# A change to a kernel

A Trainium2 kernel in Tile for eight cores. Each change is traced through the code before it is run; then its result is given, and at the end why.

## The inputs

From the reference program:

~~~python
kernel_name = 'mk_xattn_seq_d2_seqx_r2_ea539b'
~~~

The reference program's inputs, by name, type and shape, before any split over the cores:

~~~text
x: bfloat16 [4, 1024, 512]
ctx_768: bfloat16 [4, 1024, 384]
L0_xattn_Wq: bfloat16 [512, 1024]
L0_xattn_Wk: bfloat16 [384, 1024]
L0_xattn_Wv: bfloat16 [384, 1024]
L0_xattn_Wo: bfloat16 [1024, 512]
L0_xattn_bo: bfloat16 [512]
L0_xattn_gamma: bfloat16 [512]
L0_xattn_beta: bfloat16 [512]
L1_xattn_norm_w: bfloat16 [512]
L1_xattn_wq: bfloat16 [512, 512]
L1_xattn_wkv: bfloat16 [384, 1024]
L1_xattn_wout: bfloat16 [512, 512]
~~~

## The kernel

This version passes the check below. Lines that stand in the diff are not repeated here, as marked.

~~~python
# ... lines 1 to 3 stand in the diff
from concourse import bass, mybir
from concourse.libnrt import PhysicalAddress, logical_to_physical_core_id
from concourse.kernels.custom_comms.operand import get_peer_info
F32 = mybir.dt.float32
BF = mybir.dt.bfloat16
ALU = mybir.AluOpType
ACTF = mybir.ActivationFunctionType
AX = mybir.AxisListType
ET = mybir.EngineType
P = 128
SHIFT = 30.0
GROUPS = [list(range(8))]
def input_shard_spec():
    return {
        "x": (("core_a", "core_b"), "hbm", None),
        "ctx_768": (("core_a", "core_b"), "hbm", None),
    }
def _rope_tables():
    inv_freq = 1.0 / 10000.0 ** (np.arange(0, 32, 2, dtype=np.float32) / 32)
# ... lines 23 to 29 stand in the diff
    return get_peer_info(arm.pa, PhysicalAddress.from_phys(phys, node_id=arm.node_id_4))
def kernel(tc, ins, outs):
    nc = tc.nc
    out = outs[0]
    pid = nc.sync.partition_id()
    half = pid % 2
# ... lines 36 to 87 stand in the diff
        nc.sync.dma_start(w1o_sb[:], ins["L1_xattn_wout"].rearrange("(k p) n -> p k n", p=P))
# ... lines 89 to 109 stand in the diff
            return t[g][:, KN:KN + VN].rearrange("p (k h d) -> p k h d", k=4, d=65)
        def v1_ap(t):
            return t[:, K1N:K1N + V1N].rearrange("p (k h d) -> p k h d", k=4, d=33)
# ... lines 113 to 122 stand in the diff
        xh = sb.tile([P, 4, 512], BF, name="xh", tag="xh")
        for b in range(2):
            for n in (2 * b, 2 * b + 1):
                nc.vector.bn_stats(st[:, n, :], x_sb[:, n, :])
                nc.vector.bn_aggr(mv[:, n, :], st[:, n, :])
            sl = slice(2 * b, 2 * b + 2)
            nc.vector.tensor_scalar(rstd[:, sl], mv[:, sl, 1], 1e-5, None, ALU.add)
            nc.gpsimd.tensor_tensor(rstd[:, sl], rstd[:, sl], mhalf[:, 0:2], ALU.pow)
            for n in (2 * b, 2 * b + 1):
# ... lines 132 to 191 stand in the diff
            nc.vector.scalar_tensor_tensor(x1[:, q, :], ps[:], 0.125, x1[:, q, :], ALU.mult, ALU.add)
            nc.vector.bn_stats(rst[:, q, :], x1[:, q, :])
            nc.vector.bn_aggr(rmv[:, q, :], rst[:, q, :])
            nc.vector.scalar_tensor_tensor(rr[:, q:q + 1], rmv[:, q, 0:1], rmv[:, q, 0:1], rmv[:, q, 1:2],
                                           ALU.mult, ALU.add)
            nc.vector.tensor_scalar(rr[:, q:q + 1], rr[:, q:q + 1], 1e-5, None, ALU.add)
# ... lines 198 to 204 stand in the diff
                                        xn[:, 2 * b + n, k * P:(k + 1) * P], ident[:])
            nc.vector.tensor_copy(xnT[:, :, b * 256:(b + 1) * 256], ps[:].rearrange("p (k c) -> p k c", k=4))
        def rope_norm(ps, tab, writes, qscale):
            raw = wk2.tile([P, 512], BF, name="raw", tag="raw")
            t1 = wk2.tile([P, 512], BF, name="t1", tag="t1")
            t2 = wk2.tile([P, 512], BF, name="t2", tag="t2")
# ... lines 211 to 217 stand in the diff
            nsb = tab[:, 2, :].unsqueeze(1).broadcast_to([P, 16, 16])
            psb = tab[:, 3, :].unsqueeze(1).broadcast_to([P, 16, 16])
            nc.vector.tensor_tensor(t1[:].rearrange("p (h d) -> p h d", d=32),
                                    raw[:].rearrange("p (h d) -> p h d", d=32), cosb, ALU.mult)
            nc.vector.tensor_tensor(o4[:, :, 0, :], r4[:, :, 1, :], nsb, ALU.mult)
            nc.vector.tensor_tensor(o4[:, :, 1, :], r4[:, :, 0, :], psb, ALU.mult)
            nc.vector.tensor_tensor(t1[:], t1[:], t2[:], ALU.add)
            nc.vector.tensor_tensor(t2[:], t1[:], t1[:], ALU.mult)
            nc.vector.tensor_reduce(ss[:], t2[:].rearrange("p (h d) -> p h d", d=32), AX.X, ALU.add)
            nc.vector.tensor_scalar(ss[:], ss[:], 1e-24, qscale, ALU.max, ALU.mult)
# ... lines 228 to 259 stand in the diff
            def wr(t1, rnb):
                for par in range(2):
                    nc.vector.tensor_tensor(
                        q1t[:, q, par, :].rearrange("p (h a d) -> p h a d", a=2, d=32)[:, :, par, :],
# ... lines 264 to 300 stand in the diff
                cc.wait_inc(cc.sems[0], inc, acquire=[ev[:]])
            nc.sync.dma_start(o5[:, q, :, :].rearrange("r p d -> p r d"), ev[:])
        def pair_send(pieces, name):
            with tc.collective(replica_groups=GROUPS, shared_outs=[d[:] for d, _ in pieces],
                               sems=len(pieces), stream=name) as cc:
                for arm in tc.SwitchCoreId([ET.Pool], n=128):
                    pr = _peer(arm, (arm.logical % 8) ^ 1)
                    for (d, s), sem in zip(pieces, cc.sems):
                        cc.remote_dma(d[:], s[:], remote_sem=sem, pid=pr.peer_pid, routing_id=pr.peer_routing_id,
                                      dma_engine_mask=pr.peer_dma_mask)
                        cc.wait_inc(sem, bin(pr.peer_dma_mask).count("1"), acquire=[d[:]])
        chunks = []
        for p in range(8):
            for kp in range(2):
                chunks.append(("A", 0, p, kp))
        for p in range(8):
            for kp in range(2, 4):
                chunks.append(("B", 0, p, kp))
# ... lines 319 to 328 stand in the diff
            return (KVo, kt) if kt < 4 else (KVr, kt - 4)
        def S(i):
            kind, b, u, kk = chunks[i]
            s = psS.tile([P, 2, 512], F32, name="S", tag="S")
            if kind != "D":
                for j in range(2):
                    T, kt = src0(2 * kk + j)
                    for h in range(2):
                        r = slice(64 * h, 64 * h + 64)
                        nc.tensor.matmul(s[:, h, j * 256:(j + 1) * 256],
                                         lhsT=kt_ap(T, u // 4, u % 4)[r, kt * P:(kt + 1) * P],
                                         rhs=QT[r, u, b * 256:(b + 1) * 256], start=True, stop=True,
                                         skip_group_check=True)
            else:
# ... lines 343 to 350 stand in the diff
            pt = pP.tile([P, 2, 512], BF, name="Pt", tag="Pt")
            nc.scalar.activation(pt[:], st_S.pop(i)[:], ACTF.Exp, bias=(0.0 if kind == "D" else -SHIFT))
            st_P[i] = pt
        def A(i):
            kind, b, u, kk = chunks[i]
            pt = st_P.pop(i)
            if kind != "D":
                first, last = kk == (2 if kind == "B" else 0), kk == (1 if kind == "A" else 3)
                if first:
                    acc[0] = psA.tile([P, 512], F32, name="acc", tag="acc")
                a = acc[0]
                for j in range(2):
                    T, kt = src0(2 * kk + j)
                    for h in range(2):
                        for q in range(2):
                            o = (h * 2 + q) * 65
                            nc.tensor.matmul(a[:, o:o + 65],
                                             lhsT=pt[:, h, j * 256 + q * P:j * 256 + (q + 1) * P],
                                             rhs=v_ap(T, u // 4)[:, kt, 2 * (u % 4) + h, :],
                                             start=(first and j == 0 and h == 0 and q == 0),
                                             stop=(last and j == 1), skip_group_check=True)
                if last:
                    if kind == "A":
                        nc.vector.tensor_copy(part[:, u, :], a[:, 0:260])
                        return
                    tot = wk2.tile([P, 260], F32, name="tot", tag="tot")
                    if kind == "B":
                        nc.vector.tensor_tensor(tot[:], a[:, 0:260], part[:, u, :], ALU.add)
                    else:
                        nc.vector.tensor_copy(tot[:], a[:, 0:260])
                    tv = tot[:].rearrange("p (h q d) -> p h q d", h=2, d=65)
                    dsl = D0[:, 2 * u:2 * u + 2, 2 * b:2 * b + 2]
                    rc = wk2.tile([P, 2, 2], F32, name="rc", tag="rc")
                    nc.vector.tensor_copy(dsl, tv[:, :, :, 64])
                    nc.vector.reciprocal(rc[:], dsl)
                    nc.vector.tensor_tensor(
                        O[:, 2 * b:2 * b + 2, u * P:(u + 1) * P].rearrange("p q (h d) -> p h q d", h=2),
                        tv[:, :, :, 0:64], rc[:].unsqueeze(3).broadcast_to([P, 2, 2, 64]), ALU.mult)
            else:
                if kk == 0:
# ... lines 391 to 494 stand in the diff
~~~

## The check

Each version is built for the chip and then run in the instruction-level simulator with its race detector on. The run must end, and the outputs must be finite and agree with the reference within bounds. A version can fail by a data race, a semaphore race, a deadlock, NaN or inf, wrong values, a read of memory that it has not written, or a refusal by the build. The simulator fills memory that was never written with NaN and refuses most reads of bytes that still belong to an earlier tile. Tile gives a tile its slot at its first write; tiles of one tag take their slots in the order in which the code first writes them, while other ready work may be reordered; a deadlock over slots is found when the kernel is built.

## Change 1, to the kernel above

~~~diff
--- before.py
+++ after.py
@@ -1,3 +1,4 @@
+import ml_dtypes
 import numpy as np
 from collections import deque
 from contextlib import ExitStack
@@ -23,7 +24,7 @@
     t = np.arange(1024, dtype=np.float32)
     fr = np.einsum("i,j->ij", t, inv_freq).astype(np.float32)
     c, s = np.cos(fr), np.sin(fr)
-    return np.ascontiguousarray(np.concatenate([c, c, -s, s], axis=-1).astype(np.float32))
+    return np.ascontiguousarray(np.concatenate([c, c, -s, s], axis=-1).astype(ml_dtypes.bfloat16))
 def _peer(arm, rank):
     base = arm.logical - arm.logical % 8
     phys = logical_to_physical_core_id(base + rank, arm.node_id_4)
@@ -36,52 +37,52 @@
     x_d = ins["x"].rearrange("a t d -> (a t) d")
     ctx_d = ins["ctx_768"].rearrange("a t d -> (a t) d")
     rope = nc.inline_tensor(_rope_tables(), name="rope_tab")
-    ident_d = nc.inline_tensor(np.eye(128, dtype=np.float32), name="ident_tab")
+    ident_d = nc.inline_tensor(np.eye(128).astype(ml_dtypes.bfloat16), name="ident_tab")
     with ExitStack() as es:
         sb = es.enter_context(tc.tile_pool(name="sb", bufs=1))
         wk2 = es.enter_context(tc.tile_pool(name="wk2", bufs=2))
         pP = es.enter_context(tc.tile_pool(name="pP", bufs=6))
         psS = es.enter_context(tc.psum_pool(name="psS", bufs=3))
-        psA = es.enter_context(tc.psum_pool(name="psA", bufs=1))
-        psM = es.enter_context(tc.psum_pool(name="psM", bufs=1))
+        psA = es.enter_context(tc.psum_pool(name="psA", bufs=2))
         mhalf = sb.tile([P, 16], F32, name="mhalf")
         nc.gpsimd.memset(mhalf[:], -0.5)
         ident = sb.tile([P, P], BF, name="ident")
-        nc.gpsimd.dma_start(ident[:], ident_d[:, :])
         gam = sb.tile([P, 4], F32, name="gam")
         bet = sb.tile([P, 4], F32, name="bet")
         nw = sb.tile([P, 4], F32, name="nw")
         bo = sb.tile([P, 512], BF, name="bo")
         x_sb = sb.tile([P, 4, 512], BF, name="x_sb")
         ctx_sb = sb.tile([P, 4, 384], BF, name="ctx_sb")
-        x_r = x_d[:, :].rearrange("(n p) d -> p n d", p=P)
-        nc.sync.dma_start(x_sb[:, 0:2, :], x_r[:, 0:2, :])
-        nc.scalar.dma_start(ctx_sb[:], ctx_d[:, :].rearrange("(n p) d -> p n d", p=P))
         wk_sb = sb.tile([P, 3, 1024], BF, name="wk_sb")
-        wq_sb = sb.tile([P, 4, 1024], BF, name="wq_sb")
+        wq_sb = sb.tile([P, 4, 1024], BF, name="wq_sb", tag="wq")
         wv_sb = sb.tile([P, 3, 1024], BF, name="wv_sb")
         wo_sb = sb.tile([P, 8, 512], BF, name="wo_sb")
         w1q_sb = sb.tile([P, 4, 512], BF, name="w1q_sb")
         w1kv_sb = sb.tile([P, 3, 1024], BF, name="w1kv_sb")
         w1o_sb = sb.tile([P, 4, 512], BF, name="w1o_sb")
+        rtab = sb.tile([P, 4, 4, 16], BF, name="rtab")
+        x_r = x_d[:, :].rearrange("(n p) d -> p n d", p=P)
+        ctx_r = ctx_d[:, :].rearrange("(n p) d -> p n d", p=P)
         wk_r = ins["L0_xattn_Wk"].rearrange("(k p) n -> p k n", p=P)
         wq_r = ins["L0_xattn_Wq"].rearrange("(k p) n -> p k n", p=P)
         wv_r = ins["L0_xattn_Wv"].rearrange("(k p) n -> p k n", p=P)
-        nc.sync.dma_start(wk_sb[:, :, 0:512], wk_r[:, :, 0:512])
-        nc.scalar.dma_start(wq_sb[:, :, 0:512], wq_r[:, :, 0:512])
+        nc.sync.dma_start(x_sb[:, 0:2, :], x_r[:, 0:2, :])
+        nc.scalar.dma_start(ident[:], ident_d[:, :])
+        nc.scalar.dma_start(ctx_sb[:], ctx_r)
         with nc.allow_non_contiguous_dma(reason="small"):
             nc.gpsimd.dma_start(gam[:], ins["L0_xattn_gamma"].rearrange("(k p) -> p k", p=P))
             nc.gpsimd.dma_start(bet[:], ins["L0_xattn_beta"].rearrange("(k p) -> p k", p=P))
             nc.gpsimd.dma_start(nw[:], ins["L1_xattn_norm_w"].rearrange("(k p) -> p k", p=P))
-        nc.gpsimd.dma_start(bo[:], ins["L0_xattn_bo"].rearrange("(o n) -> o n", o=1).broadcast_to([P, 512]))
+        nc.sync.dma_start(wk_sb[:, :, 0:256], wk_r[:, :, 0:256])
+        nc.scalar.dma_start(wq_sb[:, :, 0:256], wq_r[:, :, 0:256])
         nc.sync.dma_start(wv_sb[:, :, 0:512], wv_r[:, :, 0:512])
+        nc.sync.dma_start(wk_sb[:, :, 256:1024], wk_r[:, :, 256:1024])
+        nc.sync.dma_start(wq_sb[:, :, 256:1024], wq_r[:, :, 256:1024])
         nc.sync.dma_start(x_sb[:, 2:4, :], x_r[:, 2:4, :])
-        nc.sync.dma_start(wk_sb[:, :, 512:1024], wk_r[:, :, 512:1024])
-        nc.sync.dma_start(wq_sb[:, :, 512:1024], wq_r[:, :, 512:1024])
         nc.sync.dma_start(wv_sb[:, :, 512:1024], wv_r[:, :, 512:1024])
-        rtab = sb.tile([P, 4, 4, 16], BF, name="rtab")
-        rtab_f = sb.tile([P, 4, 64], F32, name="rtab_f")
-        nc.sync.dma_start(rtab_f[:], rope[bass.ds(half * 512, 512), :].rearrange("(n p) c -> p n c", p=P))
+        nc.sync.dma_start(bo[:], ins["L0_xattn_bo"].rearrange("(o n) -> o n", o=1).broadcast_to([P, 512]))
+        nc.sync.dma_start(rtab[:].rearrange("p n a b -> p n (a b)"),
+                          rope[bass.ds(half * 512, 512), :].rearrange("(n p) c -> p n c", p=P))
         nc.sync.dma_start(w1kv_sb[:], ins["L1_xattn_wkv"].rearrange("(k p) n -> p k n", p=P))
         nc.sync.dma_start(wo_sb[:], ins["L0_xattn_Wo"].rearrange("(k p) n -> p k n", p=P))
         nc.sync.dma_start(w1q_sb[:], ins["L1_xattn_wq"].rearrange("(k p) n -> p k n", p=P))
@@ -89,21 +90,21 @@
         KN, VN = 4 * 512, 4 * 8 * 65
         ctxT = sb.tile([P, 3, 512], BF, name="ctxT")
         hT = sb.tile([P, 4, 512], BF, name="hT", tag="hT")
-        KVo = [sb.tile([P, KN + VN], BF, name=f"KVo{g}", tag=f"big{g}") for g in range(2)]
-        KVr = [sb.tile([P, KN + VN], BF, name=f"KVr{g}", tag=f"big{2 + g}") for g in range(2)]
+        KVo = [sb.tile([P, KN + VN], BF, name=f"KVo{g}") for g in range(2)]
+        KVr = [sb.tile([P, KN + VN], BF, name=f"KVr{g}") for g in range(2)]
         QT = sb.tile([P, 8, 512], BF, name="QT")
-        part = sb.tile([P, 8, 260], F32, name="part")
-        O = sb.tile([P, 4, 1024], BF, name="O")
-        OT = sb.tile([P, 8, 512], BF, name="OT")
+        part = sb.tile([P, 8, 260], F32, name="part", tag="part")
+        O = sb.tile([P, 4, 1024], BF, name="O", tag="O")
+        OT = sb.tile([P, 8, 512], BF, name="OT", tag="OT")
         x1 = sb.tile([P, 4, 512], F32, name="x1")
         K1N, V1N = 4 * 512, 4 * 16 * 33
         KV1o = sb.tile([P, K1N + V1N], BF, name="KV1o")
         KV1r = sb.tile([P, K1N + V1N], BF, name="KV1r")
-        Q1z = sb.tile([P, 2, 4, 2, 256], BF, name="Q1z")
+        Q1z = sb.tile([P, 4, 4, 2, 128], BF, name="Q1z")
         q1t = sb.tile([P, 4, 2, 512], BF, name="q1t")
         k1n = sb.tile([P, 4, 512], BF, name="k1n")
         D0 = sb.tile([P, 16, 4], F32, name="D0")
-        D1 = sb.tile([P, 16, 4], F32, name="D1")
+        D1 = sb.tile([P, 4, 16], F32, name="D1")
         def kt_ap(t, g, p4):
             return t[g][:, p4 * 512:(p4 + 1) * 512]
         def v_ap(t, g):
@@ -113,10 +114,13 @@
         for g in range(2):
             nc.vector.memset(v_ap(KVo, g)[:, :, :, 64:65], 1.0)
         nc.vector.memset(v1_ap(KV1o)[:, :, :, 32:33], 1.0)
-        def misc(name, shape, dt):
-            return psM.tile(shape, dt, name=name, tag="misc")
-        def pro(name, shape, dt):
+        def ring(name, shape, dt):
             return psS.tile(shape, dt, name=name, tag="S")
+        def ecopy(eng, dst, src):
+            if eng == "a":
+                nc.scalar.copy(dst, src)
+            else:
+                nc.vector.tensor_copy(dst, src)
         st = sb.tile([P, 4, 6], F32, name="st")
         mv = sb.tile([P, 4, 2], F32, name="mv")
         rstd = sb.tile([P, 4], F32, name="rstd")
@@ -132,60 +136,67 @@
                 nc.vector.tensor_scalar(xh[:, n, :], x_sb[:, n, :], mv[:, n, 0:1], rstd[:, n:n + 1],
                                         ALU.subtract, ALU.mult)
         nc.gpsimd.memset(q1t[:], 0.0)
-        nc.gpsimd.tensor_copy(rtab[:].rearrange("p n a b -> p n (a b)"), rtab_f[:])
         for n in range(4):
             nc.gpsimd.tensor_tensor(x1[:, n, :], x_sb[:, n, :], bo[:], ALU.add)
-        def t_ctx(al, ks):
-            ps = al("tp", [P, 1024], BF)
-            for i, k in enumerate(ks):
+        def t_ctx():
+            ps = ring("tp", [P, 2048], BF)
+            for k in range(3):
                 for n in range(4):
-                    nc.tensor.transpose(ps[:, (i * 4 + n) * P:(i * 4 + n + 1) * P],
+                    nc.tensor.transpose(ps[:, (k * 4 + n) * P:(k * 4 + n + 1) * P],
                                         ctx_sb[:, n, k * P:(k + 1) * P], ident[:])
-            w = len(ks) * 512
-            nc.vector.tensor_copy(ctxT[:, ks[0]:ks[-1] + 1, :].rearrange("p k c -> p (k c)"), ps[:, 0:w])
-        def t_h(al, b):
-            ps = al("tp", [P, 1024], BF)
+            nc.scalar.copy(ctxT[:, 0:2, :].rearrange("p k c -> p (k c)"), ps[:, 0:1024])
+            nc.vector.tensor_copy(ctxT[:, 2, :], ps[:, 1024:1536])
+        def t_h(b, acts):
+            ps = ring("tp", [P, 1024], BF)
             for k in range(4):
                 for n in range(2):
                     nc.tensor.transpose(ps[:, (k * 2 + n) * P:(k * 2 + n + 1) * P],
                                         xh[:, 2 * b + n, k * P:(k + 1) * P], ident[:])
             for k in range(4):
-                nc.vector.tensor_scalar(hT[:, k, b * 256:(b + 1) * 256], ps[:, k * 256:(k + 1) * 256],
-                                        gam[:, k:k + 1], bet[:, k:k + 1], ALU.mult, ALU.add)
-        def q_proj(al, b, p2):
-            ps = al("qp", [P, 2, 256], F32)
-            for i in range(2):
-                p = 2 * p2 + i
+                o, i = hT[:, k, b * 256:(b + 1) * 256], ps[:, k * 256:(k + 1) * 256]
+                if k in acts:
+                    nc.scalar.activation(o, i, ACTF.Identity, bias=bet[:, k:k + 1], scale=gam[:, k:k + 1])
+                else:
+                    nc.vector.tensor_scalar(o, i, gam[:, k:k + 1], bet[:, k:k + 1], ALU.mult, ALU.add)
+        def q_proj(b, p0, np_, e):
+            ps = ring("qp", [P, 4, 256], F32)
+            for i in range(np_):
+                p = p0 + i
                 for k in range(4):
                     nc.tensor.matmul(ps[:, i, :], lhsT=wq_sb[:, k, p * P:(p + 1) * P],
                                      rhs=hT[:, k, b * 256:(b + 1) * 256], start=(k == 0), stop=(k == 3))
-            nc.vector.tensor_copy(QT[:, 2 * p2:2 * p2 + 2, b * 256:(b + 1) * 256], ps[:, 0:2, :])
-        def k_proj(al, p):
-            ps = al("kp", [P, 512], F32)
-            for k in range(3):
-                nc.tensor.matmul(ps[:, 0:512], lhsT=wk_sb[:, k, p * P:(p + 1) * P],
-                                 rhs=ctxT[:, k, :], start=(k == 0), stop=(k == 2))
-            nc.vector.tensor_copy(kt_ap(KVo, p // 4, p % 4), ps[:, 0:512])
-        def v_proj(al, kt, g):
-            ps = al("vp", [P, 512], F32)
-            for k in range(3):
-                nc.tensor.matmul(ps[:, 0:512], lhsT=ctxT[:, k, kt * P:(kt + 1) * P],
-                                 rhs=wv_sb[:, k, g * 512:(g + 1) * 512], start=(k == 0), stop=(k == 2))
-            nc.vector.tensor_copy(v_ap(KVo, g)[:, kt, :, 0:64], ps[:, 0:512].rearrange("p (h d) -> p h d", d=64))
-        def ot_tr(b, g):
-            ps = misc("otp", [P, 4, 256], BF)
-            for i in range(4):
+                if i % 2:
+                    ecopy(e[i // 2], QT[:, p - 1:p + 1, b * 256:(b + 1) * 256], ps[:, i - 1:i + 1, :])
+        def k_proj(p0, e):
+            ps = ring("kp", [P, 2, 512], F32)
+            for i, ei in enumerate(e):
+                p = p0 + i
+                for k in range(3):
+                    nc.tensor.matmul(ps[:, i, :], lhsT=wk_sb[:, k, p * P:(p + 1) * P],
+                                     rhs=ctxT[:, k, :], start=(k == 0), stop=(k == 2))
+                ecopy(ei, kt_ap(KVo, p // 4, p % 4), ps[:, i, :])
+        def v_proj(kt0, g, e):
+            ps = ring("vp", [P, 2, 512], F32)
+            for i, ei in enumerate(e):
+                kt = kt0 + i
+                for k in range(3):
+                    nc.tensor.matmul(ps[:, i, :], lhsT=ctxT[:, k, kt * P:(kt + 1) * P],
+                                     rhs=wv_sb[:, k, g * 512:(g + 1) * 512], start=(k == 0), stop=(k == 2))
+                ecopy(ei, v_ap(KVo, g)[:, kt, :, 0:64], ps[:, i, :].rearrange("p (h d) -> p h d", d=64))
+        def ot_tr(b):
+            ps = ring("otp", [P, 8, 256], BF)
+            for p in range(8):
                 for n in range(2):
-                    p = 4 * g + i
-                    nc.tensor.transpose(ps[:, i, n * P:(n + 1) * P], O[:, 2 * b + n, p * P:(p + 1) * P], ident[:])
-            nc.vector.tensor_copy(OT[:, 4 * g:4 * g + 4, b * 256:(b + 1) * 256], ps[:])
+                    nc.tensor.transpose(ps[:, p, n * P:(n + 1) * P], O[:, 2 * b + n, p * P:(p + 1) * P], ident[:])
+                if p % 4 == 3:
+                    nc.vector.tensor_copy(OT[:, p - 3:p + 1, b * 256:(b + 1) * 256], ps[:, p - 3:p + 1, :])
         rst = sb.tile([P, 4, 6], F32, name="rst")
         rmv = sb.tile([P, 4, 2], F32, name="rmv")
         rr = sb.tile([P, 4], F32, name="rr")
         xn = sb.tile([P, 4, 512], BF, name="xn", tag="xh")
         xnT = sb.tile([P, 4, 512], BF, name="xnT", tag="hT")
         def wo_proj(q):
-            ps = misc("wo", [P, 512], F32)
+            ps = ring("wo", [P, 512], F32)
             for p in range(8):
                 nc.tensor.matmul(ps[:], lhsT=OT[:, p, q * P:(q + 1) * P], rhs=wo_sb[:, p, :],
                                  start=(p == 0), stop=(p == 7))
@@ -198,7 +209,7 @@
             nc.gpsimd.tensor_tensor(rr[:, q:q + 1], rr[:, q:q + 1], mhalf[:, 0:1], ALU.pow)
             nc.vector.tensor_scalar(xn[:, q, :], x1[:, q, :], rr[:, q:q + 1], None, ALU.mult)
         def xn_tr(b):
-            ps = misc("tp", [P, 1024], BF)
+            ps = ring("tp", [P, 1024], BF)
             for k in range(4):
                 for n in range(2):
                     nc.tensor.transpose(ps[:, (k * 2 + n) * P:(k * 2 + n + 1) * P],
@@ -211,7 +222,7 @@
             ss = wk2.tile([P, 16], F32, name="ss", tag="ss")
             rn = wk2.tile([P, 16], F32, name="rn", tag="rn")
             rnb = wk2.tile([P, 16], BF, name="rnb", tag="rnb")
-            nc.vector.tensor_copy(raw[:], ps[:])
+            nc.vector.tensor_copy(raw[:], ps)
             r4 = raw[:].rearrange("p (h a d) -> p h a d", a=2, d=16)
             o4 = t2[:].rearrange("p (h a d) -> p h a d", a=2, d=16)
             cosb = tab[:, 0:2, :].rearrange("p a d -> p (a d)").unsqueeze(1).broadcast_to([P, 16, 32])
@@ -228,32 +239,28 @@
             nc.gpsimd.tensor_tensor(rn[:], ss[:], mhalf[:], ALU.pow)
             nc.vector.tensor_copy(rnb[:], rn[:])
             writes(t1, rnb)
-        def k1_proj(kt):
-            ps = misc("k1p", [P, 512], F32)
-            for k in range(3):
-                nc.tensor.matmul(ps[:], lhsT=ctxT[:, k, kt * P:(kt + 1) * P],
-                                 rhs=w1kv_sb[:, k, 0:512], start=(k == 0), stop=(k == 2))
+        def kv1_proj(kt, e):
+            ps = ring("k1p", [P, 2, 512], F32)
+            for i in range(2):
+                for k in range(3):
+                    nc.tensor.matmul(ps[:, i, :], lhsT=ctxT[:, k, kt * P:(kt + 1) * P],
+                                     rhs=w1kv_sb[:, k, i * 512:(i + 1) * 512], start=(k == 0), stop=(k == 2))
             def wr(t1, rnb):
                 nc.vector.tensor_tensor(k1n[:, kt, :].rearrange("p (h d) -> p h d", d=32),
                                         t1[:].rearrange("p (h d) -> p h d", d=32),
                                         rnb[:].unsqueeze(2).broadcast_to([P, 16, 32]), ALU.mult)
-            rope_norm(ps, rtab[:, kt], wr, 1.0)
-        def v1_proj(kt):
-            ps = misc("vp", [P, 512], F32)
-            for k in range(3):
-                nc.tensor.matmul(ps[:], lhsT=ctxT[:, k, kt * P:(kt + 1) * P],
-                                 rhs=w1kv_sb[:, k, 512:1024], start=(k == 0), stop=(k == 2))
-            nc.vector.tensor_copy(v1_ap(KV1o)[:, kt, :, 0:32], ps[:].rearrange("p (h d) -> p h d", d=32))
-        def k1_tr(t2):
-            ps = misc("k1t", [P, 1024], BF)
-            for i in range(2):
-                t = 2 * t2 + i
+            ecopy(e, v1_ap(KV1o)[:, kt, :, 0:32], ps[:, 1, :].rearrange("p (h d) -> p h d", d=32))
+            rope_norm(ps[:, 0, :], rtab[:, kt], wr, 1.0)
+        def k1_tr():
+            ps = ring("k1t", [P, 2048], BF)
+            for t in range(4):
                 for j in range(4):
-                    nc.tensor.transpose(ps[:, (i * 4 + j) * P:(i * 4 + j + 1) * P],
+                    nc.tensor.transpose(ps[:, (t * 4 + j) * P:(t * 4 + j + 1) * P],
                                         k1n[:, j, t * P:(t + 1) * P], ident[:])
-            nc.vector.tensor_copy(KV1o[:, t2 * 1024:(t2 + 1) * 1024], ps[:])
+                if t % 2:
+                    nc.vector.tensor_copy(KV1o[:, (t - 1) * 512:(t + 1) * 512], ps[:, (t - 1) * 512:(t + 1) * 512])
         def q1_proj(q):
-            ps = misc("q1p", [P, 512], F32)
+            ps = ring("q1p", [P, 512], F32)
             for k in range(4):
                 nc.tensor.matmul(ps[:], lhsT=xnT[:, k, q * P:(q + 1) * P], rhs=w1q_sb[:, k, :],
                                  start=(k == 0), stop=(k == 3))
@@ -264,37 +271,31 @@
                         t1[:].rearrange("p (h a d) -> p h a d", a=2, d=32)[:, :, par, :],
                         rnb[:].rearrange("p (h a) -> p h a", a=2)[:, :, par].unsqueeze(2).broadcast_to([P, 8, 32]),
                         ALU.mult)
-            rope_norm(ps, rtab[:, q], wr, 1.0 / 32.0)
-        def q1_tr(b, t2):
-            ps = misc("q1tp", [P, 1024], BF)
-            i = 0
-            for t in (2 * t2, 2 * t2 + 1):
-                for par in range(2):
-                    for n in range(2):
-                        nc.tensor.transpose(ps[:, i * P:(i + 1) * P], q1t[:, 2 * b + n, par, t * P:(t + 1) * P],
-                                            ident[:])
-                        i += 1
-            nc.vector.tensor_copy(Q1z[:, b, 2 * t2:2 * t2 + 2].rearrange("p t a c -> p (t a c)"), ps[:])
+            rope_norm(ps[:], rtab[:, q], wr, 1.0 / 32.0)
+        def q1_tr(q):
+            ps = ring("q1tp", [P, 1024], BF)
+            for i in range(8):
+                t, par = i // 2, i % 2
+                nc.tensor.transpose(ps[:, i * P:(i + 1) * P], q1t[:, q, par, t * P:(t + 1) * P], ident[:])
+            nc.vector.tensor_copy(Q1z[:, q].rearrange("p t a c -> p (t a c)"), ps[:])
         O1 = sb.tile([P, 4, 512], BF, name="O1", tag="xh")
         O1T = sb.tile([P, 4, 512], BF, name="O1T", tag="hT")
         yb = sb.tile([P, 4, 512], BF, name="yb")
         evs = {}
-        def o1_tr(b):
-            ps = misc("o1t", [P, 1024], BF)
-            for k in range(4):
-                for n in range(2):
-                    nc.tensor.transpose(ps[:, (k * 2 + n) * P:(k * 2 + n + 1) * P],
-                                        O1[:, 2 * b + n, k * P:(k + 1) * P], ident[:])
-            nc.vector.tensor_copy(O1T[:, :, b * 256:(b + 1) * 256], ps[:].rearrange("p (k c) -> p k c", k=4))
-        def w1o_proj(q, al=misc):
-            ps = al("w1o", [P, 512], F32)
+        def o1_tr(q):
+            ps = ring("o1t", [P, 512], BF)
+            for k in range(4):
+                nc.tensor.transpose(ps[:, k * P:(k + 1) * P], O1[:, q, k * P:(k + 1) * P], ident[:])
+            nc.vector.tensor_copy(O1T[:, :, q * P:(q + 1) * P], ps[:].rearrange("p (k c) -> p k c", k=4))
+        def w1o_proj(q):
+            ps = ring("w1o", [P, 512], F32)
             for k in range(4):
                 nc.tensor.matmul(ps[:], lhsT=O1T[:, k, q * P:(q + 1) * P], rhs=w1o_sb[:, k, :],
                                  start=(k == 0), stop=(k == 3))
             nc.vector.tensor_tensor(yb[:, q, :], ps[:], x1[:, q, :], ALU.add)
         o5 = out.rearrange("b (h n p) d -> (b h) n p d", h=2, p=P)
         def send_out(q):
-            ev = sb.tile([P, 8, 512], BF, name=f"ev{q}", tag=f"big{q}")
+            ev = sb.tile([P, 8, 512], BF, name=f"ev{q}", tag=("wq", "part", "OT", "O")[q])
             with tc.collective(replica_groups=GROUPS, shared_outs=[ev[:]], sems=1, stream=f"out{q}") as cc:
                 inc = cc.remote_dma_broadcast_einops(ev[:], yb[:, q, :], remote_sem=cc.sems[0],
                                                      repeat="R p f -> S p R f")
@@ -319,10 +320,10 @@
         for p in range(8):
             for kp in range(4):
                 chunks.append(("C", 1, p, kp))
-        for b in range(2):
-            for t in range(4):
+        for q in range(4):
+            for tp in range(2):
                 for kt in range(8):
-                    chunks.append(("D", b, t, kt))
+                    chunks.append(("D", q, tp, kt))
         n = len(chunks)
         st_S, st_P, acc = {}, {}, {}
         def src0(kt):
@@ -343,8 +344,11 @@
                 T, kt = (KV1o, kk) if kk < 4 else (KV1r, kk - 4)
                 for h in range(2):
                     r = slice(64 * h, 64 * h + 64)
-                    nc.tensor.matmul(s[:, h, :], lhsT=T[r, u * 512 + kt * P:u * 512 + (kt + 1) * P],
-                                     rhs=Q1z[r, b, u].rearrange("p a c -> p (a c)"), start=True, stop=True)
+                    for tt in range(2):
+                        c = (2 * u + tt) * 512 + kt * P
+                        nc.tensor.matmul(s[:, h, tt * 256:(tt + 1) * 256], lhsT=T[r, c:c + P],
+                                         rhs=Q1z[r, b, 2 * u + tt].rearrange("p a c -> p (a c)"),
+                                         start=True, stop=True, skip_group_check=True)
             st_S[i] = s
         def E(i):
             kind = chunks[i][0]
@@ -391,104 +395,88 @@
                     acc[0] = psA.tile([P, 512], F32, name="acc", tag="acc")
                 a = acc[0]
                 T, kt = (KV1o, kk) if kk < 4 else (KV1r, kk - 4)
-                for h in range(4):
-                    for q in range(2):
-                        o = (h * 2 + q) * 33
-                        nc.tensor.matmul(a[:, o:o + 33],
-                                         lhsT=pt[:, h // 2, (h % 2) * 256 + q * P:(h % 2) * 256 + (q + 1) * P],
-                                         rhs=v1_ap(T)[:, kt, 4 * u + h, :],
-                                         start=(kk == 0 and h == 0 and q == 0), stop=(kk == 7),
-                                         skip_group_check=True)
+                for i in range(8):
+                    tt, h, par = i // 4, (i // 2) % 2, i % 2
+                    c = tt * 256 + par * P
+                    nc.tensor.matmul(a[:, i * 33:(i + 1) * 33], lhsT=pt[:, h, c:c + P],
+                                     rhs=v1_ap(T)[:, kt, 8 * u + i, :],
+                                     start=(kk == 0 and i == 0), stop=(kk == 7), skip_group_check=True)
                 if kk == 7:
                     tot = wk2.tile([P, 264], F32, name="tot1", tag="tot1")
                     nc.vector.tensor_copy(tot[:], a[:, 0:264])
-                    tv = tot[:].rearrange("p (h q d) -> p h q d", h=4, d=33)
-                    dsl = D1[:, 4 * u:4 * u + 4, 2 * b:2 * b + 2]
-                    rc = wk2.tile([P, 4, 2], F32, name="rc1", tag="rc1")
-                    nc.vector.tensor_copy(dsl, tv[:, :, :, 32])
+                    tv = tot[:].rearrange("p (h d) -> p h d", d=33)
+                    dsl = D1[:, b, 8 * u:8 * u + 8]
+                    rc = wk2.tile([P, 8], F32, name="rc1", tag="rc1")
+                    nc.vector.tensor_copy(dsl, tv[:, :, 32])
                     nc.vector.reciprocal(rc[:], dsl)
                     nc.vector.tensor_tensor(
-                        O1[:, 2 * b:2 * b + 2, u * P:(u + 1) * P].rearrange("p q (h d) -> p h q d", h=4),
-                        tv[:, :, :, 0:32], rc[:].unsqueeze(3).broadcast_to([P, 4, 2, 32]), ALU.mult)
+                        O1[:, b, u * 256:(u + 1) * 256].rearrange("p (h d) -> p h d", d=32),
+                        tv[:, :, 0:32], rc[:].unsqueeze(2).broadcast_to([P, 8, 32]), ALU.mult)
         for k in range(4):
             nc.gpsimd.tensor_scalar(w1q_sb[:, k, :], w1q_sb[:, k, :], nw[:, k:k + 1], 0.0, ALU.mult, ALU.add)
         man = tc.manual_schedule(engines={ET.PE, ET.Activation})
         man.__enter__()
-        t_ctx(pro, [0, 1])
-        t_ctx(misc, [2])
-        k_proj(pro, 0)
-        t_h(pro, 0)
-        q_proj(misc, 0, 0)
+        t_ctx()
+        k_proj(0, "a")
+        t_h(0, (1, 3))
+        q_proj(0, 0, 2, "v")
         tasks = deque()
         def add(d, fn, *a):
             tasks.append((d, lambda: fn(*a)))
+        add(0, v_proj, 0, 0, "va")
+        add(0, v_proj, 2, 0, "va")
+        add(0, k_proj, 1, "v")
+        add(1, k_proj, 2, "va")
+        add(1, q_proj, 0, 2, 2, "v")
+        add(2, k_proj, 4, "va")
+        add(2, v_proj, 0, 1, "va")
+        add(3, v_proj, 2, 1, "va")
+        add(3, q_proj, 0, 4, 4, "va")
+        add(4, k_proj, 6, "va")
+        add(4.5, lambda: pair_send([(KVr[g], KVo[g]) for g in range(2)], "kv0"))
+        add(6, t_h, 1, ())
+        add(7, q_proj, 1, 0, 4, "va")
+        add(8, q_proj, 1, 4, 4, "va")
         for kt in range(4):
-            add(0, v_proj, misc, kt, 0)
-        add(0, k_proj, misc, 1)
-        add(1, k_proj, misc, 2)
-        add(1, q_proj, misc, 0, 1)
-        add(2, k_proj, misc, 3)
-        add(2, lambda: None)
-        add(3, k_proj, misc, 4)
-        add(3, q_proj, misc, 0, 2)
-        for kt in range(4):
-            add(3 + kt / 4, v_proj, misc, kt, 1)
-        add(4, k_proj, misc, 5)
-        add(5, k_proj, misc, 6)
-        add(5, q_proj, misc, 0, 3)
-        add(6, k_proj, misc, 7)
-        add(6.5, lambda: pair_send([(KVr[g], KVo[g]) for g in range(2)], "kv0"))
-        add(8, t_h, misc, 1)
-        for p2 in range(4):
-            add(9 + 2 * p2, q_proj, misc, 1, p2)
-            add(10 + 2 * p2, k1_proj, p2)
-        for kt in range(4):
-            add(16 + kt, v1_proj, kt)
-        add(18, k1_tr, 0)
-        add(18.5, k1_tr, 1)
+            add(10 + 2 * kt, kv1_proj, kt, "v")
+        add(18, k1_tr)
         add(18.6, lambda: pair_send([(KV1r, KV1o)], "kv1"))
-        add(19, ot_tr, 0, 0)
-        add(19.5, ot_tr, 0, 1)
-        add(20.5, wo_proj, 0)
-        add(21.5, wo_proj, 1)
+        add(18, ot_tr, 0)
+        add(20, wo_proj, 0)
+        add(22, wo_proj, 1)
         add(24, xn_tr, 0)
         add(25, q1_proj, 0)
         add(26, q1_proj, 1)
-        add(29, q1_tr, 0, 0)
-        add(30, q1_tr, 0, 1)
-        add(34, ot_tr, 1, 0)
-        add(34.5, ot_tr, 1, 1)
+        add(28, q1_tr, 0)
+        add(29, q1_tr, 1)
+        add(34, ot_tr, 1)
         add(35, wo_proj, 2)
-        add(36, wo_proj, 3)
+        add(37, wo_proj, 3)
         add(39, xn_tr, 1)
         add(40, q1_proj, 2)
         add(41, q1_proj, 3)
-        add(44, q1_tr, 1, 0)
-        add(45, q1_tr, 1, 1)
-        add(50, o1_tr, 0)
-        add(51, w1o_proj, 0)
-        add(52, lambda: (w1o_proj(1), send_out(0), send_out(1)))
-        S(0)
-        E(0)
-        S(1)
-        E(1)
+        add(43, q1_tr, 2)
+        add(44, q1_tr, 3)
+        for q in range(3):
+            add(42 + 8 * q, o1_tr, q)
+            add(43 + 8 * q, w1o_proj, q)
+            add(43 + 8 * q, send_out, q)
+        for j in (0, 1):
+            S(j)
+            E(j)
         nper = n // 2
         for m in range(nper):
-            while tasks and tasks[0][0] <= m:
-                tasks.popleft()[1]()
             for j in (2 * m + 2, 2 * m + 3):
                 if j < n:
                     S(j)
                     E(j)
-            for j in (2 * m - 1, 2 * m):
-                if 0 <= j:
-                    A(j)
-        A(n - 1)
+            while tasks and tasks[0][0] <= m:
+                tasks.popleft()[1]()
+            for j in (2 * m, 2 * m + 1):
+                A(j)
         while tasks:
             tasks.popleft()[1]()
-        o1_tr(1)
-        w1o_proj(2)
-        send_out(2)
+        o1_tr(3)
         w1o_proj(3)
         send_out(3)
         man.__exit__(None, None, None)
~~~

### Trace

1. Hunks in order.
   - The tables become bf16 through `ml_dtypes`.
   - `psM` goes, `psA` gets two bufs, and the loads are reordered (`wk_sb` and `wq_sb` split at column 256, `rtab` loaded directly).
   - `wq_sb`, `part`, `O` and `OT` get tags, and `KVo`/`KVr` lose theirs. `Q1z` and `D1` are reshaped.
   - Prologue, projection and transpose helpers allocate from `ring` (psS, tag "S"), with `ecopy` choosing ScalarE or VectorE.
   - `ev{q}` takes tags wq, part, OT, O.
   - D chunks become (q, tp, kt), and S and A for D are rewritten.
   - The task list is rebuilt. In the main loop `S(j); E(j)` now comes before the task drain, and A moves to `(2 * m, 2 * m + 1)`.

2. PSUM. "S" tiles are `[P, 2, 512]` F32, 4096 B, two banks, times 3 gives six. `psA` is one bank times 2. The total is 8, exactly the eight 2 KiB banks that the Trainium skill's PSUM page gives. Ring shapes: `[P, 2048]` BF is 4096 B, `[P, 4, 256]` F32 is 4096 B, `[P, 8, 256]` BF is 4096 B. None exceeds the slot. A 512-column F32 half starts on a bank boundary, so each matmul stays in one bank.

3. Tables and loads. `ident_d` is now bf16 into a bf16 `ident` on the scalar queue. `rope` is bf16 into `rtab`, so no cast is asked of a hardware queue. The `rtab` view merges (a b) to 64 columns, which matches c, c, -s, s at 16 each. The first `k_proj` reads `wk_sb` columns 0:128 and the first `q_proj` columns 0:256, both within the first split load. These agree.

4. `t_h` with `acts` (1, 3): `activation(o, i, Identity, bias=bet, scale=gam)` computes gam*x+bet, the same formula as the `tensor_scalar`. Both scalars are `[P, 1]` F32. Legal.

5. Does reuse by `ev` collide? `ev` is 8192 B. `wq_sb` is 4*1024*2 = 8192 B, `part` 8*260*4 = 8320 B, `OT` and `O` 8192 B each. `wq_sb` is last read by `q_proj(1, 4, 4)` at m=8, `part` by the B chunks (through chunk 31, m=15), `O` by `ot_tr(1)` at m=34, `OT` by `wo_proj(3)` at m=37. The earliest send is `add(43, send_out, 0)`, popped at m=44 behind `add(44, q1_tr, 3)`. All four tenants are finished in program order by then.

6. D chunks. There are 16+16+32 = 64 chunks before them and 4*2*8 = 64 of them, so n = 128 and `nper` = 64. S reads `c = (2 * u + tt) * 512 + kt * P`; at u=1, tt=1, kt=3 the end is 1536+384+128 = 2048 = K1N, in bounds. In A, `i` maps to tt=i//4, h=(i//2)%2, par=i%2, so the head is 8u+i, agreeing with `v1_ap(T)[:, kt, 8 * u + i, :]` and with output column u*256+i*32. `start` is set only at kk=0, i=0; later columns find their bits clear and overwrite. Correct.

7. `Q1z` timing: S(64) is issued at m=31, `q1_tr(0)` at m=28; S(80) at m=39, `q1_tr(1)` at 29; S(96) at m=47, `q1_tr(2)` at 43; S(112) at m=55, `q1_tr(3)` at 44. Each write comes first.

8. Tag "xh": `O1` is first written by A(71) at m=35, while `xn` is still used until `xn_tr(1)` at m=39. Could that lock? The write is on VectorE, outside `manual_schedule(engines={ET.PE, ET.Activation})`, so other ready VectorE work may pass it. Only one `tot1` of two is held before m=39 drains. PE needs nothing from `O1` until `o1_tr(0)`. No cycle shows.

9. First trips of the reordered loop. The code before it issues `t_ctx()`, `k_proj(0, "a")`, `t_h`, `q_proj(0, 0, 2, "v")`. `k_proj(0, "a")` has one element in `e`, so i=0 only: it writes `kt_ap(KVo, 0, 0)`, which is `KVo[0][:, 0:512]`. `q_proj` writes QT rows p=0 and 1 for b=0. S(0) and S(1) are chunks ("A",0,0,0) and ("A",0,0,1), u=0, both covered.

10. At m=0 the loop takes j=2 and 3 first. `chunks` is filled by p, then kp in range(2), so chunk 2 is ("A", 0, 1, 0) with u=1. S(2) reads `kt_ap(T, u // 4, u % 4)` = `KVo[0][r, 512:1024]`, in slices kt*P. Who has written those bytes? The V ones memset covers only columns from KN=2048 on. The sole writer for p=1 is `add(0, k_proj, 1, "v")`, drained by `while tasks and tasks[0][0] <= m`, which now stands after S(2), E(2), S(3), E(3). In the removed order the drain stood first and ran `k_proj` 1 at m=0.

11. Could the scheduler lift `k_proj(1)` above S(2)? Both are PE work in a manual order, and Tile derives dependencies from traced order, so the copy into `KVo` becomes a write after S(2)'s read. No line closes the gap.

12. m=1: S(4), S(5) have u=2; `k_proj(2, "va")` and `q_proj(0, 2, 2, "v")`, both at date 1, follow them in that same trip. So columns 1024:1536 of `KVo[0]` and QT row 2 are unwritten as well. At m=2, u=3 was written at m=1. At m=3, u=4 needs `k_proj(4)` from m=2, but `q_proj(0, 4, 4)` carries date 3 and follows S(8): QT row 4 is late too. The tasks were dated to be drained before S.

13. Weighing. Layout, banks, tags and D indexing hold. S(2) reads SBUF bytes of `KVo[0]` never written at that point, on every schedule and as the first fault met. The simulator's fill there is NaN, so NaN would follow through Exp, but the cause met first is the unwritten read. The forecast is a failure by a read of memory never written.

Verdict before the run: it reads memory that it has not written, or goes out of bounds (chance of passing: 4 in 100).

### Result

The version read memory that it had not written, or went out of bounds.

~~~text
concourse.bass_interp.WorkerFailure: Worker process crashed during simulation: 1 (exit code 1), 2 (exit code 1), 3 (exit code 1), 4 (exit code 1), 5 (exit code 1), 6 (exit code 1), 7 (exit code 1), 8 (exit code 1)
Worker 1 raised RuntimeError: Attempt to read data for sbuf tensor KVo0_149 (id: 24) accessed memory that's uninitialized
(The other workers' errors are in this exception's `raised`, and on stderr.)
~~~

## Trying a fix

Steps 10 and 12 found it: Worker 1's uninitialized `KVo0_149` is `KVo[0]`, whose columns 512:1024 S(2) and S(3) read before `k_proj(1)`. The drain must again precede S; that also cures QT rows 2 and 4, where redating single tasks would need several edits.

~~~diff
--- before.py
+++ after.py
@@ -467,10 +467,10 @@
         nper = n // 2
         for m in range(nper):
+            while tasks and tasks[0][0] <= m:
+                tasks.popleft()[1]()
             for j in (2 * m + 2, 2 * m + 3):
                 if j < n:
                     S(j)
                     E(j)
-            while tasks and tasks[0][0] <= m:
-                tasks.popleft()[1]()
             for j in (2 * m, 2 * m + 1):
                 A(j)
~~~

Each K and Q projection now precedes its first S: u=1 at m=0, u=2 at m=1, u=4 at m=3, u=6 at m=5. V still precedes A, and at most four `Pt` tiles of six are held. PSUM and SBUF totals stay unchanged. The remaining risk is a hidden fault in the three-slot ring, the "xh" reuse at m=35 to 39 or the `ev` tags; the trace of their order shows no cycle, so a pass is likely. Chance of passing: 85 in 100.

The patched version passed the check.

The pass confirms that draining before S closes the early reads, and that the ring, the "xh" sharing and the `ev` tags hold in this check; the patched version was not run on a chip. The patch cures the fault and takes back one part of the change, S and E ahead of the same trip's tasks; the new place of A stays. No other printed place needs mending.

## Why change 1 failed

The rule comes from the code's order, and the run agrees: Tile takes dependencies from the order in which accesses are traced, so a producer traced after its reader cannot feed it. Before the change the drain stood ahead of S, so the tasks drained in trip m were traced before the chunks that S issues in trip m.

A chip would be harmed too (not run). Matmuls start and complete in program order on TensorE, by the Trainium skill's TensorE page, so S(2) would multiply whatever bytes lay there, and the scores would be wrong.

The trace in hindsight. The forecast was right, and steps 9 and 10 decided it. Recounted: S(64), S(80), S(96) and S(112) fall at m=31, 39, 47 and 55; `part` is last read by A(31) at m=15; the PSUM banks sum to 8.

Step 12 named further late writers: K block 2 and QT row 2 for S(4), QT row 4 for S(8). The patched version keeps their dates, but the drain in front of S puts them at m=1 and m=3 ahead of those reads.

The patched version keeps the `ev` tags, the "xh" sharing and the D indexing, so the questions of steps 5, 6 and 8 are settled for this check.

To carry over. When a loop's drain of dated producer tasks is moved behind its consumers, recheck each date against the first trip that reads its output, beginning with what must be written before the loop.
